# A change to a kernel

A Trainium2 kernel in raw Bass. Each change is traced through the code before it is run; then its result is given, and at the end why.

## The inputs

The reference program's inputs, by name, type and shape:

~~~text
L0_attn_a_h: float32 [8, 512, 128]
L0_attn_a_Wqvk: float32 [128, 384]
L0_attn_a_Wo: float32 [128, 128]
L0_attn_b_Wq: float32 [128, 128]
L0_attn_b_bq: float32 [128]
L0_attn_b_Wdown: float32 [128, 32]
L0_attn_b_bdown: float32 [32]
L0_attn_b_Wup: float32 [32, 256]
L0_attn_b_bup: float32 [256]
L0_attn_b_Wout: float32 [128, 128]
L0_attn_b_bout: float32 [128]
L0_ffn_gate_w: float32 [128, 24]
L0_ffn_gate_b: float32 [24]
L0_ffn_w1: float32 [24, 128, 512]
L0_ffn_b1: float32 [24, 512]
L0_ffn_w2: float32 [24, 512, 128]
L0_ffn_b2: float32 [24, 128]
~~~

## The kernel

This version passes the check below. Parts that the changes do not touch are left out, as marked.

~~~python
import math
from contextlib import ExitStack
import concourse.bass as bass
from concourse import mybir
F32 = mybir.dt.float32
BF16 = mybir.dt.bfloat16
I32 = mybir.dt.int32
ALU = mybir.AluOpType
ACT = mybir.ActivationFunctionType
AX = mybir.AxisListType
P = 128
D = 128
BATCH, SEQ = 8, 512
TILES = BATCH * SEQ // P
TPB = SEQ // P
H, HD = 16, 8
QUADS = H // 4
UNITS = BATCH * QUADS
STEPS = 10
LAG = 15
AHEAD = 6
SPLIT_AHEAD = 2
PT_SLOTS = 2 * STEPS
QS_RING, KT_RING, V_RING = 4, 4, 12
RING = 2 * TPB
EPS = 1e-5
NEG = -1e30
SLOTS = 6
HEADW = 64
HALF = 64
K48 = SLOTS * HD
LATENT = 32
NE, FF = 24, 512
FC = FF // P
GT = 4
TOKENS = TILES * P
REGION = TOKENS + P
DUMMY = NE * REGION
ROW_W = D + 2
STEP = 8
# ... lines 41 to 46 stand in the diff
SEND_LAG = 3
NOWHERE = 2 * 2 * TOKENS
def hybrid_layer(nc, h, Wqvk, Wo, gate_w, gate_b, w1, w2pack, b1, b2, Wq, bq, Wdown, bdown, Wup, bup, Wout, bout, out):
    ctx = ExitStack()
    with ctx:
        def sb(name, shape, dt=F32):
            return ctx.enter_context(nc.sbuf_tensor(name, shape, dt))
        def ps(name, shape, dt=F32):
            return ctx.enter_context(nc.psum_tensor(name, shape, dt))
        def sem(name):
            return ctx.enter_context(nc.semaphore(name))
        GROUPS = TILES // GT
        X = sb("X", [P, TILES, D])
        NHALF = sb("NHALF", [P, GT])
        ONE = sb("ONE", [P, 1])
        IDF = sb("IDF", [P, P])
        IDB = sb("IDB", [P, P], BF16)
        LA = sb("LA", [P, 2, P], BF16)
        RA = sb("RA", [P, HALF], BF16)
        LB = sb("LB", [P, 2, P], BF16)
        RB = sb("RB", [P, HALF], BF16)
        WQ = sb("WQ", [D, 3 * D])
        WO = sb("WO", [D, D])
# ... lines 70 to 72 left out
        QK = sb("QK", [P, 2, 2, QUADS, TPB, 4 * HD])
        R1 = sb("R1", [P, 2, D])
        QS = sb("QS", [P, QS_RING, 4 * TPB, HEADW], BF16)
        KS = sb("KS", [P, 2, 4 * TPB, HEADW], BF16)
        QT = sb("QT", [P, 2, 2, TPB, P], BF16)
        QT2 = sb("QT2", [P, 2, 2, TPB, P], BF16)
        KT = sb("KT", [P, KT_RING, 2, TPB, P], BF16)
        V = sb("V", [P, V_RING, H, HD + 1])
        PX = sb("PX", [P, 2, 4, 4])
        NMP = sb("NMP", [P, 2, 2, TPB, 4])
# ... lines 83 to 85 left out
        RS = sb("RS", [P, 4 * TPB])
        WV = sb("WV", [P, TPB, D])
        WVT = sb("WVT", [D, TPB, P])
# ... lines 89 to 92 left out
        spent_wv = WV[:, :, :].rearrange("p t c -> p (t c)")
# ... lines 94 to 102 left out
        RSD = sb("RSD", [P, RING])
        SHIFT = sb("SHIFT", [P, RING])
# ... lines 105 to 107 left out
        SHG = sb("SHG", [P, GT])
# ... lines 109 to 152 left out
        f_pow = sem("f_pow")
        f_rstd = sem("f_rstd")
# ... lines 155 to 212 left out
        QKR = in_keys[:, 0:16 * D].rearrange("p (a b h d) -> p a b h d", a=RING, b=2, h=H)
        VB = spent_qk[:, 0:8 * D].rearrange("p (a h d) -> p a h d", a=RING, h=H)
        PROD = weights[:, 8 * FF:16 * FF].rearrange("p (a h g d) -> p a h g d", a=2, h=H, g=H)
        ATT = spent_qk[:, 12 * D:16 * D].rearrange("p (a h g) -> p a h g", a=2, h=H)
        AMX = sb("AMX", [P, 2, H])
        spent_qs = QS[:, :, :, :].rearrange("p r t c -> p (r t c)").bitcast(F32)
        PROD2 = [x.rearrange("p (g h d) -> p g h d", g=H, h=H) for x in (weights[:, 16 * FF:20 * FF], spent_qs)]
        ASUM = sb("ASUM", [P, H])
        ARS = sb("ARS", [P, 2, H])
# ... lines 222 to 246 left out
        banks = [ps(f"bank{i}", [P, SEQ]) for i in range(8)]
        psA, psB = banks[0:2], banks[2:4]
        psO, psM = banks[4], banks[5]
        psT = banks[6][:, :].bitcast(BF16).rearrange("p (g s t) -> p g s t", g=2, s=TPB)
        psG = banks[7]
# ... lines 252 to 258 left out
        psXI, psH, psY = banks[0:2], banks[2:4], banks[4:6]
        psP, psF, psS = banks[0:2], banks[2], banks[4:6]
        EX = [banks[i][:, 0:H * H].rearrange("p (h g) -> p h g", h=H) for i in (3, 6)]
        x_in = [sem(f"x_in{b}") for b in range(BATCH)]
        w_in = sem("w_in")
        const_a = sem("const_a")
        const_ready = sem("const_ready")
        xn_done = sem("xn_done")
        xT_done = sem("xT_done")
        xT_copied = sem("xT_copied")
        qkv_done = sem("qkv_done")
        qk_copied = sem("qk_copied")
# ... lines 271 to 293 left out
        wvT_done = sem("wvT_done")
        wvT_copied = sem("wvT_copied")
        wo_done = sem("wo_done")
        x1_done = sem("x1_done")
        out_sent = sem("out_sent")
        const_v = sem("const_v")
        zeros_in = sem("zeros_in")
        h_v = h.rearrange("b (t p) d -> p (b t) d", p=P)
        out_v = out.rearrange("b (t p) d -> p (b t) d", p=P)
        block = ctx.enter_context(nc.Block())
        def wait(eng, semaphore, n):
            if not isinstance(n, int) or n > 0:
                eng.wait_ge(semaphore, n)
        def exists(T):
            return not isinstance(T, int) or 0 <= T < TILES
        def routed(n):
            return not isinstance(n, int) or 0 <= n < TILES // GT
        STATS_J = {5: 0, 6: 1, 7: 2, 8: 3, 10: 4, 11: 5}
        NORM_J = {13: 0, 14: 1, 17: 2, 18: 3}
        TURN_J, COPY_J, SECOND_J, LOGITS_J, EXP_J, RANKS_J = 20, 21, 22, 23, 35, 36
        TOP_J = {24: 0, 25: 1, 26: 2, 27: 3, 28: 4, 29: 5, 30: 6, 31: 7, 32: 8, 33: 9, 34: 10, 35: 11}
        ROWS_J = {37: 0, 38: 1, 40: 2, 41: 3}
# ... lines 316 to 322 stand in the diff
        def ready(u):
            return min(max(u, 0), UNITS)
        def batches_added(u):
            return min(max((u - 2) // 4, 0), BATCH)
        def routes(n):
            return [(g, n - 40 * g - 60) for g in range(GROUPS) if 0 <= n - 40 * g - 60 < 80]
        def ffn_consts_pool(pool):
            pool.memset(UT[:, :], 1.0).then_inc(f_const, 1)
            pool.memset(ONESB[:, :], 1.0).then_inc(f_const, 1)
            pool.memset(ONES_E[:, :], 1.0).then_inc(f_const, 1)
            pool.memset(ONER[:, :], 1.0).then_inc(f_const, 1)
            pool.memset(XI[:, :, :], 0.0).then_inc(f_const, 1)
            pool.iota(IOTA_E[:, :], pattern=[[1, NE]], base=0, channel_multiplier=0,
                      allow_small_or_imprecise_dtypes=True).then_inc(f_const, 1)
            pool.iota(IOTA_J[:, :], pattern=[[0, 1]], base=0, channel_multiplier=1,
                      allow_small_or_imprecise_dtypes=True).then_inc(f_const, 1)
            pool.iota(RUN0[:, :], pattern=[[REGION, NE]], base=0, channel_multiplier=0,
                      allow_small_or_imprecise_dtypes=True).then_inc(f_const, 1)
            pool.iota(DEST[:, :, :], pattern=[[P, TILES], [TOKENS, 2]], base=0, channel_multiplier=1).then_inc(f_const, 1)
            pool.wait_ge(f_const, 9)
            pool.affine_select(out=UT[:, :], in_=UT[:, :], compare_op=ALU.is_gt, fill=0.0, base=0,
                               pattern=[[1, P]], channel_multiplier=-1).then_inc(f_const, 1)
            pool.iota(XI_I[:, :, D + 1], pattern=[[0, STEP]], base=NOWHERE, channel_multiplier=0).then_inc(f_const, 1)
# ... lines 346 to 366 left out
        def spin(pe, bank, times):
            for i in range(times):
                pe.matmul(bank[:, :], ZB[:, 0:P], ZB[:, :], start=True, stop=True)
        def tiles_at(x, T, count=1):
            return x[:, bass.ds(T, count), :]
        def row_at(x, T):
            return x[:, bass.ds(T, 1), :].rearrange("p a d -> p (a d)")
        def group_stats(dve, n, T0, par, i):
            if i == 0:
                wait(dve, f_var, n)
            if i < 2:
                for t in range(2 * i, 2 * i + 2):
                    a = dve.bn_stats(STAT[:, t, :], row_at(X, T0 + t))
                if i == 1:
                    a.then_inc(f_stat, 1)
            if i == 2:
                dve.wait_ge(f_stat, n + 1)
            if i >= 2:
                a = dve.bn_aggr(MEAN[:, par * GT + i - 2, :], STAT[:, i - 2, :])
            if i == 5:
                a.then_inc(f_var, 1)
# ... lines 388 to 395 left out
        def group_deviation(pool, n, par):
            group = slice(par * GT, (par + 1) * GT)
            deviation(pool, n, MEAN[:, group, :], RSD[:, group], SHIFT[:, group], f_var, f_pow, f_rstd)
# ... lines 399 to 407 left out
        def group_power(pool, n, par):
            group = slice(par * GT, (par + 1) * GT)
            power(pool, n, MEAN[:, group, :], RSD[:, group], SHIFT[:, group], f_eps, bf_pow, f_rstd)
# ... lines 411 to 414 left out
        def route_stats(dve, n, T0, i):
            if i == 0:
                wait(dve, r_var, n)
            if i < 2:
                for t in range(2 * i, 2 * i + 2):
                    a = dve.bn_stats(STG[:, t, :], row_at(X, T0 + t))
# ... lines 421 to 432 left out
        def route_normalize(act, n, par, T0, t):
# ... lines 434 to 436 left out
            a = act.activation(XG[:, par, t, 0, 0:D], row_at(X, T0 + t), ACT.Identity, scale=RSG[:, t:t + 1],
                               bias=SHG[:, t:t + 1])
# ... lines 439 to 443 left out
        def route_transpose(pe, n, par):
            pe.wait_ge(r_xg, n + 1)
            wait(pe, r_pos, n)
            for t in range(GT):
                mm = pe.transpose(psG[:, t * P:(t + 1) * P], XG[:, par, t, 0, 0:D], IDF[:, :])
            mm.then_inc(r_xT, 1)
        def route_copy(act, n):
            act.wait_ge(r_xT, n + 1)
            act.activation(XGT[:, :, :], psG[:, :].rearrange("p (t c) -> p t c", t=GT), ACT.Copy).then_inc(r_xTc, 1)
        def route_second(act, n, par):
            act.wait_ge(r_xg, n + 1)
            act.activation(XG[:, par, :, 1, 0:D], XG[:, par, :, 0, 0:D], ACT.Copy).then_inc(r_xg2, 1)
# ... lines 456 to 471 left out
        def route_top(dve, n, i):
# ... lines 473 to 477 left out
            if i in (1, 7):
                a = dve.tensor_reduce(TOP[:, k, :], LG[:, :, :], AX.X, ALU.max)
# ... lines 480 to 483 left out
            if i in (4, 10):
                a = dve.tensor_reduce(IDX[:, :], CAND[:, :, :], AX.X, ALU.min)
# ... lines 486 to 489 left out
            if i == 7:
                a = dve.tensor_reduce(TOP2, LG[:, :, :], AX.X, ALU.max)
# ... lines 492 to 508 left out
        def route_rows(dve, n, par, i):
# ... lines 510 to 524 left out
            if i == 2:
                for k in range(2):
                    c = dve.tensor_reduce(POSF[:, :, k], O1H[k][:, :, :], AX.X, ALU.add)
# ... lines 528 to 536 left out
        def keep_scaled(act, n, T0):
            act.wait_ge(r_more, n - GROUPS + 1)
            for t in range(GT):
                a = act.activation(row_at(X, T0 + t), row_at(X, T0 + t), ACT.Identity, scale=RSG1[:, t:t + 1], bias=SHG[:, t:t + 1])
            a.then_inc(r_xadd, 1)
        def route_keep(eng, n, par, T0):
            eng.tensor_tensor(tiles_at(X, T0, GT), tiles_at(X, T0, GT), XG[:, par, :, 0, 0:D], ALU.add).then_inc(r_xadd, 1)
# ... lines 544 to 555 left out
        def expert_tables(dve, ph):
# ... lines 557 to 566 left out
            link(dve.tensor_reduce(ERF[:, 0:1], CMP[:, :], AX.X, ALU.add))
            link(dve.tensor_tensor(CMP[:, :], CMP[:, :], TF[:, :], ALU.mult))
            link(dve.tensor_reduce(ERF[:, 1:2], CMP[:, :], AX.X, ALU.add))
# ... lines 570 to 609 left out
        def experts_sp(sp, ph):
# ... lines 611 to 632 left out
            def send_group(g):
                sp.wait_ge(f_done, GROUPS + g + 1)
                sp.dma_start(out_v[:, g * GT:(g + 1) * GT, :], X[:, g * GT:(g + 1) * GT, :]).then_inc(out_sent, 16)
# ... lines 636 to 665 left out
        def experts_act(act, ph):
# ... lines 667 to 670 left out
            def gelu(j, u):
                e = tile_number(j)
                act.wait_ge(f_up, base + j + 1)
                for c in range(FC):
                    a = act.activation(HT[:, u % 2, c, :], psH[u % 2][:, c * P:(c + 1) * P], ACT.Gelu,
                                       bias=B1[:, bass.ds(e * FC + c, 1)])
# ... lines 677 to 683 left out
        def experts_pe(pe, ph):
            base = ph * ROW_TILES
            def turn(j, u):
                pe.wait_ge(f_load[u], per_buffer(ph, j, 2))
                pe.transpose(psXI[u % 2][:, 0:P], XI[:, u, 0:D], IDF[:, :]).then_inc(f_xiT, 1)
# ... lines 689 to 710 left out
            spin(pe, banks[6], SPIN_FLAT)
            pe.wait_ge(e_flat, ph + 1)
            for i in range(2):
                mm = pe.matmul(psG[0:1, i * P:i * P + ROW_TILES], ERF[:, i:i + 1], IDF[0:ROW_TILES, 0:ROW_TILES],
                               start=True, stop=True)
            mm.then_inc(e_turned, 1)
            spin(pe, banks[6], SPIN_ROWS)
# ... lines 718 to 723 left out
        def combine(eng, ph, g, par):
            n = ph * GROUPS + g
            x = tiles_at(X, GT * g, GT)
# ... lines 727 to 763 left out
        def attb_pool(pool):
            def products(T, s):
                par, heads = s % 2, H // 4
# ... lines 767 to 769 left out
                for a in range(0, H, heads):
                    pool.tensor_tensor(PROD[:, par, a:a + heads], q[:, a:a + heads].unsqueeze(2).broadcast_to([P, heads, H, HD]),
                                       k.unsqueeze(1).broadcast_to([P, heads, H, HD]), ALU.mult).then_inc(b_prod, 1)
# ... lines 773 to 790 left out
        def attb_pe(pe):
            def turn_in(T, s):
                pe.wait_ge(b_xs, T + 1)
                wait(pe, b_v, T - 1)
                pe.transpose(psP[s % 2][:, 0:P], XS[:, s % 2, :], IDF[:, :]).then_inc(b_xsT, 1)
                if T < 4:
                    spin(pe, psF, SPIN_EXPS if T == 3 else SPIN_TURNED)
            def queries(T, s):
# ... lines 799 to 803 left out
                if T < 3:
                    spin(pe, psF, SPIN_QUERIES)
# ... lines 806 to 808 left out
            def turn_out(T, s):
                pe.wait_ge(b_wv, T + 1)
                wait(pe, b_x, T)
                pe.transpose(psF[:, 0:P], BWV[:, s % 2, :], IDF[:, :]).then_inc(b_wvT, 1)
# ... lines 813 to 816 left out
            def total(T, s, half):
# ... lines 818 to 820 left out
                for v in range(half * H // 2, (half + 1) * H // 2):
                    mm = pe.matmul(psS[s % 2][:, 0:D], IDF[:, :], PROD2[s % 2][:, v, :, :], start=(v == 0), stop=(v == H - 1))
                if half == 1:
                    mm.then_inc(b_sum, 1)
            def slot(T, s, g):
                if s % GT == 0 and routed(g - 3):
                    if g - 3 == GROUPS - 1:
                        spin(pe, banks[6], SPIN_RANKS)
# ... lines 829 to 835 left out
                if s % GT == 1 and routed(g - 2):
                    if g - 2 == GROUPS - 1:
                        pe.wait_ge(b_p2, TILES)
                        spin(pe, banks[6], SPIN_TURN)
# ... lines 840 to 848 left out
                if s % GT == 1 and routed(g - 2):
                    if g - 2 == GROUPS - 1:
                        spin(pe, banks[6], SPIN_LOGITS)
                    route_logits(pe, GROUPS + g - 2)
            over_eights(slot)
        def attb_act(act):
            def turned_in(T, s):
                act.wait_ge(b_xsT, T + 1)
                act.activation(XST[:, s % 2, :], psP[s % 2][:, 0:P], ACT.Copy).then_inc(b_xst, 1)
            def latents(T, s):
                act.wait_ge(b_ql, T + 1)
                act.activation(LT[0:LATENT, s % 2, :], psP[s % 2][0:LATENT, D:D + P], ACT.Identity, bias=BD_B[:, :]).then_inc(b_lat, 1)
            def copies(T, s):
                ps_ = psP[s % 2]
                kv = ps_[:, 2 * D:4 * D].rearrange("p (h c) -> p h c", h=H)
                act.wait_ge(b_kv, T + 1)
                wait(act, b_prod, 4 * (T - 7))
                act.activation(QKR[:, s, 0], ps_[:, 0:D].rearrange("p (h c) -> p h c", h=H), ACT.Copy, scale=float(HD) ** -0.5).then_inc(b_qk, 1)
                act.activation(QKR[:, s, 1], kv[:, :, 0:HD], ACT.Copy).then_inc(b_qk, 1)
                wait(act, b_p2, T - 7)
                act.activation(VB[:, s], kv[:, :, HD:2 * HD], ACT.Copy).then_inc(b_v, 1)
            def normalize(T, s, g):
                if s % GT == 0:
                    act.wait_ge(f_rstd, GROUPS + g + 1)
                act.activation(XS[:, s % 2, :], row_at(X, T), ACT.Identity, scale=RSD[:, s:s + 1],
                               bias=SHIFT[:, s:s + 1]).then_inc(b_xs, 1)
            def exps(T, s):
# ... lines 876 to 878 left out
                for h in range(H):
                    a = act.activation(EX[s % 2][:, h, :], ATT[:, s % 2, h, :], ACT.Exp, bias=AMX[:, s % 2, h:h + 1])
                a.then_inc(b_ex, 1)
            def slot(T, s, g):
# ... lines 883 to 892 left out
                if exists(T - 2):
                    act.wait_ge(b_wvT, T - 1)
                    act.activation(BWVT[:, s % 2, :], psF[:, 0:P], ACT.Copy).then_inc(b_wvt, 1)
# ... lines 896 to 909 left out
        def attb_dve(dve):
            def tile_at(x, T):
                return x[:, bass.ds(T, 1), :].rearrange("p a d -> p (a d)")
            def slot(T, s, g):
                V = (s - 1) % RING
                if exists(T):
                    dve.wait_ge(b_prod, 4 * (T + 1))
                    wait(dve, b_ex, T - 1)
                    dve.tensor_reduce(ATT[:, s % 2], PROD[:, s % 2], AX.X, ALU.add).then_inc(b_att, 1)
                if exists(T):
                    dve.wait_ge(b_att, T + 1)
                    dve.tensor_reduce(AMX[:, s % 2, :], ATT[:, s % 2], AX.X, ALU.max, negate=True).then_inc(b_max, 1)
                if exists(T - 3):
                    dve.wait_ge(b_o, T - 2)
                    dve.tensor_tensor(tile_at(X, T - 3), tile_at(X, T - 3), psF[:, 0:D], ALU.add).then_inc(b_x, 1)
                if exists(T - 1):
                    dve.wait_ge(b_ex, T)
                    dve.tensor_reduce(ASUM[:, :], EX[V % 2], AX.X, ALU.add).then_inc(b_red2, 1)
                    wait(dve, b_sum, T - 2)
                    dve.tensor_tensor(PROD2[V % 2],
                                      EX[V % 2].rearrange("p h g -> p g h").unsqueeze(3).broadcast_to([P, H, H, HD]),
                                      VB[:, V].unsqueeze(2).broadcast_to([P, H, H, HD]), ALU.mult).then_inc(b_p2, 1)
                    dve.wait_ge(b_red2, T)
                    wait(dve, b_wv, T - 2)
                    dve.reciprocal(ARS[:, V % 2, :], ASUM[:, :]).then_inc(b_rs, 1)
                if exists(T - 2):
# ... lines 936 to 938 left out
                    dve.tensor_tensor(BWV[:, s % 2, :].rearrange("p (h d) -> p h d", h=H),
                                      psS[s % 2][:, 0:D].rearrange("p (h d) -> p h d", h=H),
                                      ARS[:, s % 2, :].unsqueeze(2).broadcast_to([P, H, HD]), ALU.mult).then_inc(b_wv, 1)
# ... lines 942 to 944 left out
                if s % GT == 1 and 1 <= g + 2 < GROUPS:
# ... lines 946 to 949 left out
                    for i in range(6):
                        group_stats(dve, GROUPS + g + 2, GT * (g + 2), g % 2, i)
                    add_eps(dve, GROUPS + g + 2, MEAN[:, g % 2 * GT:g % 2 * GT + GT, :], f_var, f_eps)
                if s % GT == 1 and routed(g - 1):
                    dve.wait_ge(b_x, GT * (g - 1) + 2)
                    route_stats(dve, GROUPS + g - 1, GT * (g - 1), 0)
                if s % GT == 2 and routed(g - 2):
                    for i in range(6):
                        route_top(dve, GROUPS + g - 2, i)
                if s % GT == 2 and routed(g - 1):
                    dve.wait_ge(b_x, GT * g)
                    for i in range(1, 6):
                        route_stats(dve, GROUPS + g - 1, GT * (g - 1), i)
                    add_eps(dve, GROUPS + g - 1, MEG, r_var, r_eps)
                if s % GT == 0 and routed(g - 2):
                    keep_more(dve, GROUPS + g - 2)
                if s % GT == 3 and routed(g - 2):
                    for i in range(6, 12):
                        route_top(dve, GROUPS + g - 2, i)
            combine(dve, 0, 0, 0)
            dve.wait_ge(f_done, 1)
            for i in range(6):
                group_stats(dve, GROUPS, 0, 0, i)
            add_eps(dve, GROUPS, MEAN[:, 0:GT, :], f_var, f_eps)
            over_eights(slot)
# ... lines 975 to 984 stand in the diff
                             w2pack[a:a + W2_EXPERTS, :, :].rearrange("e p n -> p e n")).then_inc(w2_in, 16)
            sp.dma_start(B1[:, :], b1).then_inc(w2_in, 16)
            attb_load(sp)
            sp.dma_start(B2R[:, :], b2.broadcast_to([P, NE * D])).then_inc(b2_in, 16)
            experts_sp(sp, 0)
            experts_sp(sp, 1)
            sp.wait_ge(out_sent, 16 * GROUPS)
        def split_parts(pool, u):
            q, k = (QK[:, u // QUADS % 2, i, u % QUADS].rearrange("p t (h d) -> p (t h) d", d=HD) for i in range(2))
            qs, ks = (m[:, :, 0:K48].rearrange("p h (c d) -> p h c d", c=SLOTS) for m in (QS[:, u % QS_RING], KS[:, u % 2]))
            rq, rk = (R1[:, i, :].rearrange("p (h d) -> p h d", h=H) for i in range(2))
            def spread(x, n):
                return x.unsqueeze(2).broadcast_to([P, H, n, HD])
            def ones(n):
                return ONE[:, :].unsqueeze(2).unsqueeze(3).broadcast_to([P, H, n, HD])
            pool.wait_ge(qk_copied, TPB * (u // QUADS + 1))
            wait(pool, q2T_done, u - QS_RING + 1)
            wait(pool, kT_done, u - 1)
            pool.tensor_tensor(qs[:, :, 0:3, :], spread(q, 3), ones(3), ALU.mult).then_inc(hi_done, 1)
            pool.tensor_tensor(ks[:, :, 2:5, :], spread(k, 3), ones(3), ALU.mult).then_inc(hi_done, 1)
            pool.wait_ge(hi_done, 2 * u + 2)
            pool.tensor_tensor(rq, q, qs[:, :, 2, :], ALU.subtract).then_inc(r1_done, 1)
            pool.tensor_tensor(rk, k, ks[:, :, 2, :], ALU.subtract).then_inc(r1_done, 1)
            pool.wait_ge(r1_done, 2 * u + 2)
            pool.tensor_tensor(qs[:, :, 3:6:2, :], spread(rq, 2), ones(2), ALU.mult).then_inc(mid_done, 1)
            pool.tensor_tensor(ks[:, :, 0:6:5, :], spread(rk, 2), ones(2), ALU.mult).then_inc(mid_done, 1)
            pool.wait_ge(mid_done, 2 * u + 2)
            pool.tensor_tensor(qs[:, :, 4, :], rq, qs[:, :, 5, :], ALU.subtract).then_inc(parts_done, 1)
            pool.tensor_tensor(ks[:, :, 1, :], rk, ks[:, :, 5, :], ALU.subtract).then_inc(parts_done, 1)
        def normalize(pool, T):
            r = T % RING
            if T % GT == 0:
                pool.wait_ge(f_rstd, T // GT + 1)
            wait(pool, xT_done, T)
            pool.tensor_scalar(XN[:, :], row_at(X, T), MEAN[:, r, 0:1], RSD[:, r:r + 1], ALU.subtract,
                               ALU.mult).then_inc(xn_done, 1)
        @block.gpsimd
        def _(pool):
            pool.memset(NHALF[:, :], -0.5).then_inc(const_a, 1)
            pool.memset(ONE[:, :], 1.0).then_inc(const_a, 1)
            pool.memset(IDF[:, :], 0.0).then_inc(const_a, 1)
            pool.memset(IDB[:, :], 0.0).then_inc(const_a, 1)
            pool.memset(LA[:, :, :], 0.0).then_inc(const_a, 1)
# ... lines 1028 to 1040 stand in the diff
                                   channel_multiplier=by_row).then_inc(const_ready, 1)
                count[0] += 1
            halves = (slice(0, HALF), slice(HALF, P))
            pool.wait_ge(const_ready, count[0])
            for rows in halves:
                mark(RA[rows, :], HALF, ALU.is_ge, NEG, 0, -1, 1)
                mark(RB[rows, :], HALF, ALU.is_ge, NEG, 0, 1, -1)
                for half in range(2):
                    mark(LA[rows, half, :], P, ALU.not_equal, 1.0, HALF * half, -1, 1)
                    mark(LB[rows, half, :], P, ALU.not_equal, 1.0, HALF * half, -1, 1)
            pool.wait_ge(const_ready, count[0])
            for half in range(2):
                pool.memset(LA[:, half, HALF * half + HALF - 1:HALF * half + HALF], 0.0).then_inc(const_ready, 1)
                pool.memset(LB[:, half, HALF * half:HALF * half + 1], 0.0).then_inc(const_ready, 1)
                count[0] += 2
            pool.wait_ge(const_ready, count[0])
            for rows in halves:
                mark(RA[rows, :], HALF, ALU.not_equal, NEG, 1 - HALF, 0, 1)
                mark(LA[rows, 1, 0:HALF], HALF, ALU.not_equal, 1.0, 1 - HALF, 0, 1)
# ... lines 1060 to 1073 stand in the diff
                for g in range(GROUPS):
                    if u == 4 * g + 8:
                        route_numbers(pool, g, g % 2, GT * g)
                    if u == 4 * g + 11:
                        route_settle(pool, g)
                    if u == 4 * g + 12 and g < GROUPS - 1:
                        route_keep(pool, g, g % 2, GT * g)
                    if u - 4 * g in SENDS:
                        route_send(pool, g, g % 2, SENDS[u - 4 * g])
            route_keep(pool, GROUPS - 1, (GROUPS - 1) % 2, GT * (GROUPS - 1))
            experts_pool(pool, 0)
            attb_pool(pool)
            experts_pool(pool, 1)
        @block.tensor
        def _(pe):
            def rows_of(j):
                return slice(HEADW * (j % 2), HEADW * (j % 2) + HEADW)
            def x_transpose(T):
                u = T - AHEAD
                pe.wait_ge(xn_done, T + 1)
                wait(pe, wv_done, ready(u - 2))
                wait(pe, x1_done, batches_added(u))
                wait(pe, v_copied, T)
                pe.transpose(psM[:, 0:P], XN[:, :], IDF[:, :]).then_inc(xT_done, 1)
            def project(T):
                pe.wait_ge(xT_copied, T + 1)
                pe.matmul(psM[:, 0:3 * D], XT[:, :], WQ[:, :], start=True, stop=True).then_inc(qkv_done, 1)
            def transposes(src, done):
                for g in range(2):
                    for t in range(TPB):
                        mm = pe.transpose(psT[:, g, t, :], src[:, 4 * t + 2 * g:4 * t + 2 * g + 2, :], IDB[:, :])
                mm.then_inc(done, 1)
            def q_transposes(u):
# ... lines 1107 to 1109 left out
                transposes(QS[:, u % QS_RING], qT_done)
            def k_transposes(u):
                pe.wait_ge(qT_copied, u + 1)
                transposes(KS[:, u % 2], kT_done)
            def q2_transposes(u):
                pe.wait_ge(m_done, u + 1)
                pe.wait_ge(kT_copied, ready(u + 2))
                transposes(QS[:, u % QS_RING], q2T_done)
# ... lines 1118 to 1123 left out
            def scoresA(n, u, k):
                bank = psA[n % 2]
# ... lines 1126 to 1128 left out
                if k < 4:
                    parts, diagonals = [(k, 3, 0)], bank[:, 384:512].unsqueeze(1)
                elif k < 8:
                    parts, diagonals = [(k - 4, 2, 0), (k - 4, 0, 384)], bank[:, 256:512].rearrange("p (m t) -> p m t", m=2)
                else:
                    parts, diagonals = [(k - 8, 1, 0), (k - 6, 1, 256)], bank[:, :].rearrange("p (m t) -> p m t", m=2)[:, :, P:2 * P]
                for i, (j, t, at) in enumerate(parts):
                    rows = slice(HEADW * (j % 2), HEADW * (j % 2) + K48)
                    pe.matmul(bank[:, at:at + (t + 1) * P], QT[rows, u % 2, j // 2, t, :],
                              KT[rows, u % KT_RING, j // 2, 0:t + 1, :], start=(i == 0), stop=False, skip_group_check=True)
                mask(diagonals, rows_of(k), LA, RA, diagonals.shape[1], scoresA_done)
            def scoresB(m, u, k):
                bank = psB[m % 2]
# ... lines 1142 to 1144 left out
                if k < 4:
                    parts, diagonals = [(k, 0, 0)], bank[:, 0:P].unsqueeze(1)
                elif k < 8:
                    parts, diagonals = [(k - 4, 1, 0), (k - 4, 3, 384)], bank[:, :].rearrange("p (m t) -> p m t", m=4)[:, 0:4:3, :]
                else:
                    parts, diagonals = [(k - 8, 2, 0), (k - 6, 2, 256)], bank[:, :].rearrange("p (m t) -> p m t", m=2)[:, :, 0:P]
                for i, (j, t, at) in enumerate(parts):
                    rows = slice(HEADW * (j % 2), HEADW * (j % 2) + K48 + 2)
                    pe.matmul(bank[:, at:at + (TPB - t) * P], KT[rows, u % KT_RING, j // 2, t, :],
                              QT2[rows, u % 2, j // 2, t:TPB, :], start=(i == 0), stop=False, skip_group_check=True)
                mask(diagonals, rows_of(k), LB, RB, diagonals.shape[1], scoresB_done)
            def pv(u, piece):
                T0, slot0 = u // QUADS * TPB, u % 2 * STEPS
                pe.wait_ge(exp_done, STEPS * u + (4, 4, 8, 10)[piece])
                if piece == 0:
                    pe.wait_ge(v_copied, T0 + TPB)
                    wait(pe, o_copied, u)
                for t, q0, q1 in (((0, 0, 256),), ((0, 256, 512),), ((1, 128, 512),), ((3, 384, 512), (2, 256, 512)))[piece]:
                    for j in range(4):
# ... lines 1164 to 1171 left out
                        mm = pe.matmul(psO[32 * j:32 * j + HD + 1, q0:q1], V[:, (T0 + t) % V_RING, 4 * (u % QUADS) + j, :], p_,
# ... lines 1173 to 1175 left out
            def o_transposes(u):
                pe.wait_ge(o_copied, u + 1)
                pe.wait_ge(v_copied, ready(u + 2 + AHEAD + 1))
                wait(pe, x1_done, batches_added(u + 2))
                wait(pe, wv_done, u)
                for t in range(TPB):
                    mm = pe.transpose(psM[:, t * P:(t + 1) * P], OS[:, u % 2, t * P:(t + 1) * P], IDF[:, :])
                mm.then_inc(oT_done, 1)
            def wv_transposes(b):
                pe.wait_ge(wv_done, QUADS * (b + 1))
                for t in range(TPB):
                    mm = pe.transpose(psM[:, t * P:(t + 1) * P], WV[:, t, :], IDF[:, :])
                mm.then_inc(wvT_done, 1)
            def out_project(b):
                pe.wait_ge(wvT_copied, b + 1)
                for t in range(TPB):
                    mm = pe.matmul(psM[:, t * P:(t + 1) * P], WVT[:, t, :], WO[:, :], start=True, stop=True)
                mm.then_inc(wo_done, 1)
            def slot(n, u, k):
                if unit(u):
                    scoresA(n, u, k)
                if 0 <= n - LAG < STEPS * UNITS:
                    scoresB(n - LAG, (n - LAG) // STEPS, (n - LAG) % STEPS)
                if unit(u - 2) and k in (0, 2, 4, 7):
                    pv(u - 2, (0, 2, 4, 7).index(k))
                if k == 1 and u % 4 == 2 and 0 <= (u - 6) // 4 < BATCH:
# ... lines 1202 to 1206 left out
                if k == 3 and u % 4 == 2 and 0 <= (u - 6) // 4 < BATCH:
                    out_project((u - 6) // 4)
                if k == 5 and exists(u + AHEAD):
                    x_transpose(u + AHEAD)
                if k == 5 and unit(u + 1):
                    k_transposes(u + 1)
                if k == 6 and exists(u + AHEAD):
                    project(u + AHEAD)
                if k == 9 and unit(u - 2):
                    o_transposes(u - 2)
                for g, j in routes(n):
                    last = g == GROUPS - 1
                    if j == TURN_J:
                        if last:
                            pe.wait_ge(q2T_copied, UNITS)
                            spin(pe, banks[6], SPIN_TURN)
                        route_transpose(pe, g, g % 2)
                    if j == LOGITS_J:
                        if last:
                            spin(pe, banks[6], SPIN_LOGITS)
                        route_logits(pe, g)
                    if j == RANKS_J:
# ... lines 1229 to 1240 stand in the diff
            pe.wait_ge(b_w_in, 16 * 8)
            pe.wait_ge(f_y, ROW_TILES)
            spin(pe, psF, SPIN_FETCH)
            attb_pe(pe)
            pe.wait_ge(b_x, TILES)
            experts_pe(pe, 1)
        @block.scalar
        def _(act):
# ... lines 1249 to 1262 stand in the diff
            def kT_copy(u):
                act.wait_ge(kT_done, u + 1)
                act.activation(KT[:, u % KT_RING], psT, ACT.Copy).then_inc(kT_copied, 1)
            def exps(m, u, k):
                if k == 0:
                    wait(act, pv_done, u - 1)
                act.wait_ge(scoresB_done, m + 1)
                act.activation(PT[:, m % PT_SLOTS, :], psB[m % 2][:, :], ACT.Exp, scale=float(D) ** -0.5).then_inc(exp_done, 1)
            def o_copy(u):
                act.wait_ge(pv_done, u + 1)
                wait(act, oT_done, u - 1)
                act.activation(OS[:, u % 2, :], psO[:, :], ACT.Copy).then_inc(o_copied, 1)
            def wvT_copy(b):
                act.wait_ge(wvT_done, b + 1)
                act.activation(WVT[:, :, :], psM[:, :].rearrange("p (t c) -> p t c", t=TPB), ACT.Copy).then_inc(wvT_copied, 1)
            def slot(n, u, k):
                if 0 <= n - LAG < STEPS * UNITS:
                    exps(n - LAG, (n - LAG) // STEPS, (n - LAG) % STEPS)
                if k == 1 and u % 4 == 2 and 0 <= (u - 6) // 4 < BATCH:
                    wvT_copy((u - 6) // 4)
                if k == 3 and unit(u + 1):
                    qT_copy(u + 1)
                if k == 5 and exists(u + AHEAD):
                    xT_copy(u + AHEAD)
# ... lines 1287 to 1293 stand in the diff
                    if j in NORM_J:
                        route_normalize(act, g, g % 2, GT * g, NORM_J[j])
                    if j == COPY_J:
                        route_copy(act, g)
                    if j == SECOND_J:
# ... lines 1299 to 1304 stand in the diff
            attb_act(act)
            experts_act(act, 1)
        @block.vector
        def _(dve):
            def q2T_copy(u):
                dve.wait_ge(q2T_done, u + 1)
                dve.tensor_copy(QT2[:, u % 2], psT).then_inc(q2T_copied, 1)
            def maxes(n, u, k):
                bank, par = psA[n % 2], u % 2
                dve.wait_ge(scoresA_done, n + 1)
                if k < 4:
                    a = dve.tensor_reduce(NM[:, par, 3, k:k + 1], bank[:, :], AX.X, ALU.max, negate=True)
                elif k < 8:
                    a = dve.tensor_reduce(PX[:, par, k - 4, :], bank[:, :].rearrange("p (m t) -> p m t", m=4), AX.X, ALU.max)
                else:
                    a = dve.tensor_reduce(NM[:, par, 1, k - 8:4:2], bank[:, :].rearrange("p (m t) -> p m t", m=2), AX.X, ALU.max,
                                          negate=True)
                a.then_inc(max_done, 1)
            def m_parts(u):
                par, qs = u % 2, QS[:, u % QS_RING]
                m = NM[:, par].rearrange("p t h -> p (t h)")
                dve.wait_ge(max_done, STEPS * (u + 1))
                dve.tensor_reduce(NM[:, par, 2, :], PX[:, par, :, 0:3], AX.X, ALU.max, negate=True)
                dve.tensor_reduce(NM[:, par, 0, :], PX[:, par, :, 3:4], AX.X, ALU.max, negate=True).then_inc(nm_done, 1)
                dve.wait_ge(nm_done, u + 1)
                dve.wait_ge(qT_done, u + 1)
                dve.tensor_reduce(qs[:, :, K48], m.unsqueeze(2), AX.X, ALU.max).then_inc(m_hi_done, 1)
                dve.wait_ge(m_hi_done, 2 * u + 1)
                dve.tensor_reduce(NMH[:, par].rearrange("p t h -> p (t h)"), qs[:, :, K48:K48 + 1], AX.X, ALU.max,
                                  negate=True).then_inc(m_hi_done, 1)
                dve.wait_ge(m_hi_done, 2 * u + 2)
                with nc.allow_low_precision(reason="the rest of the maximum behind its first bf16 part"):
                    dve.tensor_reduce(qs[:, :, K48 + 1], NMP[:, par].rearrange("p i t h -> p (t h) i"), AX.X,
                                      ALU.add).then_inc(m_done, 1)
            def weigh(u):
                q = u % QUADS
                o = psM[:, :].rearrange("p (t j c) -> p t j c", t=TPB, j=4)
                rs = RS[:, :].rearrange("p (t j) -> p t j", t=TPB)
                dve.wait_ge(oT_done, u + 1)
                dve.reciprocal(rs, o[:, :, :, HD]).then_inc(rs_done, 1)
                dve.wait_ge(rs_done, u + 1)
                if q == 0:
                    wait(dve, wvT_done, u // QUADS)
                dve.tensor_tensor(WV[:, :, 32 * q:32 * q + 32].rearrange("p t (j d) -> p t j d", j=4), o[:, :, :, 0:HD],
                                  rs.unsqueeze(3).broadcast_to([P, TPB, 4, HD]), ALU.mult).then_inc(wv_done, 1)
            def add_attention(b):
                dve.wait_ge(wo_done, b + 1)
                dve.tensor_tensor(tiles_at(X, TPB * b, TPB), tiles_at(X, TPB * b, TPB),
                                  psM[:, :].rearrange("p (t c) -> p t c", t=TPB), ALU.add).then_inc(x1_done, 1)
            def slot(n, u, k):
# ... lines 1355 to 1358 left out
                if k == 4 and u % 4 == 2 and 0 <= (u - 6) // 4 < BATCH:
                    add_attention((u - 6) // 4)
                if unit(u):
                    maxes(n, u, k)
                if k == 9 and unit(u):
                    m_parts(u)
                for g in range(2, GROUPS):
                    j = n - STEPS * (4 * g - 9)
                    if j in LN_J:
                        if j == 2:
                            dve.wait_ge(x_in[g], 16)
                        if j == 5:
                            dve.wait_ge(f_rstd, g - 1)
                            dve.wait_ge(xn_done, GT * (g - 1))
                        group_stats(dve, g, GT * g, g % 2, LN_J[j])
                for g, j in routes(n):
                    if j in STATS_J:
                        if j == 5:
                            dve.wait_ge(x1_done, g + 1)
                        route_stats(dve, g, GT * g, STATS_J[j])
                    if j in TOP_J:
                        route_top(dve, g, TOP_J[j])
                    if j in ROWS_J:
                        route_rows(dve, g, g % 2, ROWS_J[j])
            dve.memset(ZB[:, :], 0.0).then_inc(zeros_in, 1)
# ... lines 1384 to 1393 stand in the diff
            dve.wait_ge(b_const, 2)
            over_steps(slot)
            expert_tables(dve, 0)
            experts_dve(dve, 0)
            dve.wait_ge(e_link, E_LINKS)
            attb_dve(dve)
            expert_tables(dve, 1)
            experts_dve(dve, 1)
            for g in range(GROUPS):
                combine(dve, 1, g, g % len(f_yc[1]))
_OUTS = [((BATCH, SEQ, D), 'float32')]
def kernel(**inputs):
    import numpy as _np
    import concourse.bacc as _bacc
    from concourse import mybir as _mybir
    from concourse.bass_utils import run_bass_kernel_spmd as _run
    nc = _bacc.Bacc("TRN2", target_bir_lowering=False, num_devices=1)
    w1, w2, b1 = (_np.asarray(inputs[f"L0_ffn_{n}"]) for n in ("w1", "w2", "b1"))
    given = {
        "h": inputs["L0_attn_a_h"],
        "Wqvk": inputs["L0_attn_a_Wqvk"],
        "Wo": inputs["L0_attn_a_Wo"],
# ... lines 1416 to 1441 left out
~~~

## The check

Each version is built for the chip and then run in the instruction-level simulator with its race detector on. The run must end, and the outputs must be finite and agree with the reference within bounds. A version can fail by a data race, a semaphore race, a deadlock, NaN or inf, wrong values, a read of memory that it has not written, or a refusal by the build. The simulator fills memory that was never written with NaN and refuses most reads of bytes that still belong to an earlier tile.

## Change 1, to the kernel above

~~~diff
--- before.py
+++ after.py
@@ -41,6 +41,7 @@
 READ_AT = 4
 STEP_FIRST = 4
 SPIN_TURN, SPIN_LOGITS, SPIN_RANKS, SPIN_FLAT, SPIN_ROWS = 20, 3, 14, 14, 36
+SPIN_FIRST = 16
 SPIN_FETCH, SPIN_TURNED, SPIN_QUERIES, SPIN_EXPS = 48, 2, 2, 18
 ROW_TILES = STEP * -(-((2 * TOKENS - NE) // P + NE) // STEP)
 W2_EXPERTS = 6
@@ -316,7 +317,7 @@
         SENDS = {11: ((0, 0), (0, 1), (1, 0)), 12: ((1, 1), (2, 0)), 13: ((2, 1), (3, 0), (3, 1))}
         LN_J = {2: 0, 4: 1, 5: 2, 6: 3, 8: 4, 10: 5}
         def over_steps(slot):
-            for n in range(-(AHEAD + 1) * STEPS, (UNITS + 9) * STEPS):
+            for n in range((TPB - AHEAD) * STEPS, (UNITS + 9) * STEPS):
                 slot(n, n // STEPS, n % STEPS)
         def unit(u):
             return 0 <= u < UNITS
@@ -975,10 +976,13 @@
             dve.wait_ge(b_x, TILES)
         @block.sync
         def _(sp):
-            for b in range(BATCH):
+            def load_batch(b):
                 sp.dma_start(X[:, b * TPB:(b + 1) * TPB, :], h_v[:, b * TPB:(b + 1) * TPB, :]).then_inc(x_in[b], 16)
+            load_batch(0)
             sp.dma_start(WQ[:, :], Wqvk).then_inc(w_in, 16)
             sp.dma_start(WO[:, :], Wo).then_inc(w_in, 16)
+            for b in range(1, BATCH):
+                load_batch(b)
             ffn_consts_sp(sp)
             for a in range(0, NE, W2_EXPERTS):
                 sp.dma_start(W2[:, a:a + W2_EXPERTS, :],
@@ -1028,13 +1032,13 @@
             pool.memset(LB[:, :, :], 0.0).then_inc(const_a, 1)
             pool.memset(RA[:, :], 0.0).then_inc(const_a, 1)
             pool.memset(RB[:, :], 0.0).then_inc(const_a, 1)
-            pool.memset(QS[:, :, :, :], 0.0).then_inc(const_a, 1)
-            pool.memset(KS[:, :, :, 0:K48 + 2], 1.0).then_inc(const_a, 1)
-            pool.memset(KS[:, :, :, K48 + 2:HEADW], 0.0).then_inc(const_a, 1)
-            pool.wait_ge(const_a, 11)
+            pool.wait_ge(const_a, 8)
             for m in (IDF, IDB):
                 pool.affine_select(out=m[:, :], in_=m[:, :], compare_op=ALU.not_equal, fill=1.0, base=0,
                                    pattern=[[-1, P]], channel_multiplier=1).then_inc(const_ready, 1)
+            ffn_consts_pool(pool)
+            group_deviation(pool, 0, 0)
+            pool.wait_ge(f_rstd, 1)
             count = [2]
             def mark(x, width, op, fill, base, step, by_row):
                 pool.affine_select(out=x, in_=x, compare_op=op, fill=fill, base=base, pattern=[[step, width]],
@@ -1060,14 +1064,14 @@
                 mark(RB[rows, :], HALF, ALU.not_equal, NEG, 0, 0, 1)
                 mark(LB[rows, 0, HALF:P], HALF, ALU.not_equal, 1.0, 0, 0, 1)
             pool.wait_ge(const_ready, count[0])
-            ffn_consts_pool(pool)
-            for u in range(-AHEAD - 1, UNITS + 10):
+            pool.wait_ge(const_v, 5)
+            for u in range(TPB - AHEAD - 1, UNITS + 10):
                 if unit(u + SPLIT_AHEAD):
                     split_parts(pool, u + SPLIT_AHEAD)
                 for g in range(GROUPS):
                     if u == 4 * g + 7:
                         route_deviation(pool, g)
-                    if u == max(4 * g - 8, -AHEAD - 1):
+                    if g > 0 and u == max(4 * g - 8, TPB - AHEAD - 1):
                         group_deviation(pool, g, g % 2)
                 if exists(u + AHEAD + 1):
                     normalize(pool, u + AHEAD + 1)
@@ -1229,12 +1233,22 @@
                         if last:
                             spin(pe, banks[6], SPIN_RANKS)
                         route_ranks(pe, g)
-            pe.wait_ge(zeros_in, 1)
+            def first_batch():
+                pe.wait_ge(zeros_in, 1)
+                spin(pe, banks[6], SPIN_FIRST)
+                pe.wait_ge(const_ready, 2)
+                for T in range(TPB):
+                    pe.wait_ge(xn_done, T + 1)
+                    pe.transpose(psM[:, T * P:(T + 1) * P], WV[:, T, :], IDF[:, :]).then_inc(xT_done, 1)
+                pe.wait_ge(w_in, 32)
+                for T in range(TPB):
+                    pe.wait_ge(xT_copied, T + 1)
+                    pe.matmul(banks[T][:, 0:3 * D], WVT[:, T, :], WQ[:, :], start=True, stop=True).then_inc(qkv_done, 1)
+            first_batch()
             pe.wait_ge(f_const, 11)
             pe.wait_ge(f_w_in, 32)
             pe.wait_ge(const_ready, 26)
-            pe.wait_ge(w_in, 32)
-            pe.wait_ge(const_v, 2)
+            pe.wait_ge(const_v, 5)
             over_steps(slot)
             pe.wait_ge(x1_done, BATCH)
             experts_pe(pe, 0)
@@ -1249,14 +1263,26 @@
             def xT_copy(T):
                 act.wait_ge(xT_done, T + 1)
                 act.activation(XT[:, :], psM[:, 0:P], ACT.Copy).then_inc(xT_copied, 1)
-            def qkv_copy(T):
+            def qkv_copy(T, bank):
                 b = T // TPB
                 act.wait_ge(qkv_done, T + 1)
                 wait(act, parts_done, 2 * QUADS * (b - 1))
                 act.activation(QK[:, b % 2, :, :, T % TPB, :],
-                               psM[:, :].rearrange("p (i q c) -> p i q c", i=4, q=QUADS)[:, 0:3:2], ACT.Copy).then_inc(qk_copied, 1)
-                act.activation(V[:, T % V_RING, :, 0:HD], psM[:, D:2 * D].rearrange("p (h d) -> p h d", h=H),
+                               bank[:, :].rearrange("p (i q c) -> p i q c", i=4, q=QUADS)[:, 0:3:2], ACT.Copy).then_inc(qk_copied, 1)
+                act.activation(V[:, T % V_RING, :, 0:HD], bank[:, D:2 * D].rearrange("p (h d) -> p h d", h=H),
                                ACT.Copy).then_inc(v_copied, 1)
+            def first_batch():
+                act.wait_ge(x_in[0], 16)
+                act.wait_ge(f_rstd, 1)
+                for T in range(TPB):
+                    act.activation(WV[:, T, :], row_at(X, T), ACT.Identity, scale=RSD[:, T:T + 1],
+                                   bias=SHIFT[:, T:T + 1]).then_inc(xn_done, 1)
+                act.wait_ge(xT_done, TPB)
+                for T in range(TPB):
+                    act.activation(WVT[:, T, :], psM[:, T * P:(T + 1) * P], ACT.Copy).then_inc(xT_copied, 1)
+                act.wait_ge(const_v, 2)
+                for T in range(TPB):
+                    qkv_copy(T, banks[T])
             def qT_copy(u):
                 act.wait_ge(qT_done, u + 1)
                 act.activation(QT[:, u % 2], psT, ACT.Copy).then_inc(qT_copied, 1)
@@ -1287,7 +1313,7 @@
                 if k == 5 and unit(u + 1):
                     kT_copy(u + 1)
                 if k == 6 and exists(u + AHEAD):
-                    qkv_copy(u + AHEAD)
+                    qkv_copy(u + AHEAD, psM)
                 if k == 7 and unit(u - 2):
                     o_copy(u - 2)
                 for g, j in routes(n):
@@ -1299,6 +1325,7 @@
                         route_second(act, g, g % 2)
                     if j == EXP_J:
                         route_exp(act, g)
+            first_batch()
             over_steps(slot)
             experts_act(act, 0)
             act.wait_ge(b_w_in, 16 * 8)
@@ -1384,10 +1411,15 @@
             dve.memset(psO[:, :], 0.0).then_inc(const_v, 1)
             dve.memset(V[:, :, :, HD], 1.0).then_inc(const_v, 1)
             dve.memset(LT[LATENT:LATENT + 1, :, :], 1.0).then_inc(b_const, 1)
-            for g in range(2):
-                dve.wait_ge(x_in[g], 16)
-                for i in range(6):
-                    group_stats(dve, g, GT * g, g, i)
+            dve.wait_ge(x_in[0], 16)
+            for i in range(6):
+                group_stats(dve, 0, 0, 0, i)
+            dve.memset(QS[:, :, :, :], 0.0).then_inc(const_v, 1)
+            dve.memset(KS[:, :, :, 0:K48 + 2], 1.0).then_inc(const_v, 1)
+            dve.memset(KS[:, :, :, K48 + 2:HEADW], 0.0).then_inc(const_v, 1)
+            dve.wait_ge(x_in[1], 16)
+            for i in range(6):
+                group_stats(dve, 1, GT, 1, i)
             dve.wait_ge(f_w_in, 32)
             dve.wait_ge(f_const, 11)
             dve.tensor_copy(RUN[:, :], RUN0[:, :]).then_inc(b_const, 1)
~~~

### Trace

1. Hunks in order.
   - Adds `SPIN_FIRST = 16`.
   - `over_steps` now starts at n = (4-6)*10 = -20, not -70.
   - SP loads batch 0 of `X`, then `WQ` and `WO`, then batches 1 to 7.
   - Pool loses three memsets of `QS` and `KS`; its `const_a` wait goes from 11 to 8. `ffn_consts_pool` and `group_deviation(pool, 0, 0)` move up.
   - Pool waits `const_v` 5, starts its loop at u = -3, and skips g = 0 in the loop.
   - PE gains `first_batch`, using `banks[6]`, `psM`, banks 0 to 3, `WV`, `WVT`; its `const_v` wait goes from 2 to 5.
   - ACT gains `first_batch`, and `qkv_copy` takes a bank.
   - DVE takes over the `QS` and `KS` memsets, between the statistics of groups 0 and 1.

2. Counts of the constants. Pool's remaining `const_a` increments are NHALF, ONE, IDF, IDB, LA, LB, RA, RB: 8, equal to the wait. `const_v` gets psO, V, QS and two for KS: 5. `const_ready` still starts from IDF and IDB (2), `count = [2]`, and PE's later wait of 26 keeps its meaning because no mark is added or removed. The first mark follows `pool.wait_ge(const_ready, count[0])`, so PE's new wait of 2 is met only by IDF and IDB. Counts agree.

3. Can the prologue deadlock? DVE needs only `x_in[0]` before `group_stats(dve, 0, 0, 0, i)`; `f_var` reaches 1. Pool passes `f_const` 9 on its own increments, then `group_deviation` waits on `f_var`, then `f_rstd` 1. ACT waits `x_in[0]`, `f_rstd` 1, then gives `xn_done` 1 to 4. PE waits `zeros_in`, `const_ready` 2, `xn_done` 1 to 4, and gives `xT_done` 4. ACT copies, `xT_copied` 4; PE multiplies, `qkv_done` 4; ACT waits `const_v` 2 and copies out. DVE then waits for `x_in[1]`, `f_w_in` and `f_const` 11, none of which depends on PE or ACT. Pool's `const_v` 5 comes from DVE memsets that wait on nothing of Pool's. No cycle.

4. Does ACT read valid `RSD` and `SHIFT`? `group_deviation` passes both to `deviation` together with `f_rstd`. The body of `deviation` is left out, so its writing of `SHIFT` before `f_rstd` cannot be read. The attention B normalize reads the same pair after `f_rstd` via `power`, which gets the same `RSD`, `SHIFT` and `f_rstd`. The value scale*x + bias with the shift -mean*rstd is what Pool's subtract and multiply gives. Nothing printed contradicts it.

5. PSUM in `first_batch`. Transposes T = 0..3 fill `psM` columns 0, 128, 256, 384. ACT reads only after `xT_done` 4, when PE has stopped writing that bank. PE then writes banks 0, 1, 2, 3 while ACT still copies `psM`: different banks. ACT reads bank T after `qkv_done` T+1, while PE may write bank T+1: different again. DVE's memset is on `psO`, bank 4, which PE touches only after `const_v` 5. The spins write `banks[6]`, and nobody else touches it yet.

6. Who orders the next write of `psM` and of banks 0 to 3? The first slot with work is n = -15, u = -2, k = 5: `x_transpose(4)` waits `xn_done` 5, `ready(-4)` = 0, `batches_added(-2)` = 0, `v_copied` 4. `v_copied` 4 comes after the last read of bank 3, and ACT is strict FIFO by the Trainium skill's PSUM page, so all four banks and `psM` are free. `scoresA` starts at n = 0, later on the same PE queue. Their first matmul has `start=True`; by the skill's PSUM page that clears the bits of the whole bank, so bits left set by the projection do no harm to the parts issued with `start=False`.

7. Handover of semaphores between ACT and Pool. Pool's first trip, u = -3: `max(4-8, -3)` = -3 so `group_deviation(1)` runs, then `normalize(4)` waits `f_rstd` 2 and `xT_done` 4, and increments `xn_done` to 5. `xT_done` 4 needs all four ACT increments, so waits of 1 to 4 can be met only by ACT. Next trip, u = -2: `split_parts(0)` waits `qk_copied` 4, and `normalize(5)` waits `xT_done` 5, which PE gives at n = -15. A middle trip, u = 0: `group_deviation(2)`, as `max(0, -3)` = 0. The last: g = 7 at u = 20, unchanged. Every group 1 to 7 is met once.

8. Skipped steps. In the removed range n = -70..-21, the printed PE and ACT work is only tiles 0 to 3 (u = -6..-3). DVE statistics for g = 2 begin at n = -8, `routes` at n = 60. Lines 1202 to 1206 and 1355 to 1358 are left out. Units start at u + 1 = 0, so u = -1, and that is inside the range. Nothing printed is lost.

9. Reuse of `RSD`, `SHIFT`, `MEAN` half 0. DVE at j = 5 for g = 2 waits `f_rstd` 1 and `xn_done` 4 before its first bn_aggr. Pool's `group_deviation(2)` needs `f_var` 3, behind that wait, so ACT's reads of `SHIFT` are finished. `STAT` between groups 0 and 1 is held by `wait(dve, f_var, 1)`.

10. Reuse of `WV` and `WVT`. `weigh(0)` on DVE writes `WV` after `oT_done` 1, and PE issues that after the four transposes that read `WV`. PE had waited on ACT's writes, so both are ordered. `wvT_copy(0)` overwrites `WVT` after `wvT_done` 1, later in PE order than the four projections. The definitions of the views on `spent_wv` belong to lines left out; the name suggests use after attention. `X` of batch 0 is rewritten by `add_attention(0)` after `wo_done` 1, which follows ACT's reads through PE.

11. `QS` and `KS`. First writer after the DVE memset is Pool's `split_parts(0)`, behind `const_v` 5. PE reads behind its own `const_v` 5, and `m_parts` writes `QS` only after `qT_done`, which PE gives after that wait. `V`: ACT's write of columns 0 to HD-1 follows `const_v` 2, which DVE reaches with the V memset. The first two increments are psO and V in a FIFO engine, so the partial wait is sound.

12. `qkv_copy` for T = 0..3 has b = 0, so its `parts_done` wait is negative and skipped; `QK` half 0 has no earlier reader. T = 4 uses `psM` with `qkv_done` 5, the same count as before. `w_in` 32 is the full sum of both DMAs and covers `WQ`. Operands are SBUF fp32 for transposes and PSUM for ACT reads, and ACT gets [P, 1] scale and bias: legal.

13. Forecast: the riskiest new access is the reuse of banks 0 to 3 and `psM` after ACT's `qkv_copy`, closed by `wait(pe, v_copied, T)` with T = 4. The residue is the unseen body of `deviation` and unseen aliases of `WV`. A pass is expected.

Verdict before the run: it passes the check (chance of passing: 87 in 100).

### Result

The version passed the check. It also gave the right result on a Trainium2 chip.

## Why change 1 passed

A near version failed with a data race:

~~~text
RaceCondition: Serialization hazard (Pool instruction with Q7 core 4 reading SBUF partitions 64-79 then Pool instruction with Q7 core 0 reading SBUF partitions 64-79): the earlier instruction is Pool instruction #30 and engine Pool is only synchronized with Pool instructions through #29 when the current instruction issues; two Q7 cores both reading, or both writing, the same 16 SBUF partitions at the same time can corrupt data and hang the Pool engine (seen on trn2 hardware). Make the Pool engine wait for the earlier instruction's completion before it issues the current one.
Earlier instruction:
[cut]
~~~

From that version to this one:

~~~diff
--- before.py
+++ after.py
@@ -1039,4 +1039,5 @@
             ffn_consts_pool(pool)
             group_deviation(pool, 0, 0)
+            pool.wait_ge(f_rstd, 1)
             count = [2]
             def mark(x, width, op, fill, base, step, by_row):
~~~

The easiest place to break is on the Pool queue, where `group_deviation(pool, 0, 0)` now stands directly before the `mark` calls. The marks run over `halves`, so some start at partition 64. By the settled rule that Q7 cores count from the operand's start partition, core 0 serves partitions 64-79 there, while core 4 serves them in an operand that starts at 0. The message gives the deciding rule: two Q7 cores reading, or both writing, the same 16 partitions need a completion wait between the two Pool instructions. The GPSIMD page adds that consecutive Pool instructions are no barrier between cores.

`pool.wait_ge(const_ready, count[0])` waits for 2, which only the IDF and IDB selects supply. It does not cover the deviation. The added `pool.wait_ge(f_rstd, 1)` does. Without it the checker found instruction #30 (core 4) against a later one (core 0), with Pool synchronized only through #29.

Likely #30 is the end of the deviation and the later one is the first mark on `RA[rows, :]` for the upper half. The message as printed names neither, and the body of `deviation` is left out. Before the change, `pool.wait_ge(const_a, 11)` and the `const_ready` wait preceded the marks, with no deviation between. The chip gave the right result for the passing version; the near version on a chip is not run.

The trace in hindsight. The forecast was right, but its reasons were incomplete: step 1 omits the added `pool.wait_ge(f_rstd, 1)`, and no step tests Pool against Pool where the start partition moves from 0 to 64. Step 2 recounts `const_ready` correctly (2 + 12 + 4 + 8 = 26) but asks only about counts. Step 13 names bank reuse as the riskiest access; that is closed by `v_copied` 4, yet the near run broke elsewhere. Steps 3, 6 and 7 soundly close the prologue cycle, the banks and the semaphore handover. Steps 4, 8, 9 and 10 lean partly on left-out lines: the body of `deviation`, left-out slot lines and the aliases of `WV`. The pass found no fault in these on the simulated run.

To carry over. When Pool work is moved in front of Pool instructions whose operands start at another partition, check for a wait that covers the moved work's last completion, or an explicit drain, before them; a wait that older instructions alone meet does not cover it.
